# A change to a kernel

A Trainium2 kernel in raw Bass. Each change is traced through the code before it is run; then its result is given, and at the end why.

## The inputs

From the reference program:

~~~python
kernel_name = 'mk_macaron_d4_jaxref_r8_d0d5e8'
~~~

The reference program's inputs, by name, type and shape:

~~~text
L0_attn_src: float32 [16, 256, 128]
L0_attn_Wq: float32 [128, 128]
L0_attn_bq: float32 [128]
L0_attn_Wk: float32 [128, 128]
L0_attn_bk: float32 [128]
L0_attn_Wv: float32 [128, 128]
L0_attn_bv: float32 [128]
L0_attn_Wo: float32 [128, 128]
L0_attn_bo: float32 [128]
L0_ffn_wg: float32 [64, 128]
L0_ffn_shared_w1: float32 [768, 128]
L0_ffn_shared_w2: float32 [128, 384]
L0_ffn_expert_w1: float32 [64, 768, 128]
L0_ffn_expert_w2: float32 [64, 128, 384]
L1_attn_in_W: float32 [128, 128]
L1_attn_in_b: float32 [128]
L1_attn_log_dt: float32 [128]
L1_attn_C: float32 [128, 32, 2]
L1_attn_log_A_real: float32 [128, 32]
L1_attn_A_imag: float32 [128, 32]
L1_attn_D_skip: float32 [128]
L1_attn_glu_W: float32 [256, 128]
L1_attn_glu_b: float32 [256]
L1_attn_out_W: float32 [128, 128]
L1_attn_out_b: float32 [128]
L1_ffn_U1: float32 [128, 32]
L1_ffn_V1: float32 [32, 512]
L1_ffn_b1: float32 [512]
L1_ffn_U2: float32 [512, 32]
L1_ffn_V2: float32 [32, 128]
L1_ffn_b2: float32 [128]
L2_attn_Wq: float32 [128, 128]
L2_attn_Wk: float32 [128, 128]
L2_attn_Wv: float32 [128, 128]
L2_attn_Wo: float32 [128, 128]
L2_attn_global_token_indices: int32 [16]
L2_ffn_W1: float32 [512, 128]
L2_ffn_b1: float32 [512]
L2_ffn_W2: float32 [128, 512]
L2_ffn_b2: float32 [128]
L3_attn_ln_w: float32 [128]
L3_attn_ln_b: float32 [128]
L3_attn_in_proj_w: float32 [512, 128]
L3_attn_conv_w: float32 [256, 1, 4]
L3_attn_conv_b: float32 [256]
L3_attn_x_proj_w: float32 [40, 256]
L3_attn_dt_proj_w: float32 [256, 8]
L3_attn_dt_proj_b: float32 [256]
L3_attn_A_log: float32 [256, 16]
L3_attn_D: float32 [256]
L3_attn_out_proj_w: float32 [128, 256]
L3_ffn_qw: float32 [128, 128]
L3_ffn_qb: float32 [128]
L3_ffn_kw: float32 [128, 32]
L3_ffn_kb: float32 [32]
L3_ffn_vw: float32 [128, 32]
L3_ffn_vb: float32 [32]
L3_ffn_ow: float32 [128, 128]
L3_ffn_ob: float32 [128]
L3_ffn_gate_w: float32 [128, 8]
L3_ffn_w1: float32 [8, 128, 256]
L3_ffn_w2: float32 [8, 256, 128]
L3_ffn_norm1_w: float32 [128]
L3_ffn_norm2_w: float32 [128]
~~~

## The kernel

This version passes the check below. Parts that the changes do not touch are left out, as marked.

~~~python
from contextlib import ExitStack
import concourse.bass as bass
from concourse import mybir
F32 = mybir.dt.float32
BF16 = mybir.dt.bfloat16
U32 = mybir.dt.uint32
I32 = mybir.dt.int32
ALU = mybir.AluOpType
ACT = mybir.ActivationFunctionType
AX_X = mybir.AxisListType.X
P = 128
D = 128
TOKENS = 4096
SEQ = 256
TILES = TOKENS // P
TPG = 4
GROUPS = TILES // TPG
GT = TPG * P
LN_EPS = 1e-5
RMS_EPS = 1e-6
# ... lines 21 to 27 left out
class Phase:
    left = []
    def __init__(self, nc, name):
        self.nc, self.name, self.ctx, self.sems = nc, name, ExitStack(), []
# ... lines 32 to 37 left out
    def sb(self, name, shape, dt=F32):
        return self.ctx.enter_context(self.nc.sbuf_tensor(f"{self.name}_{name}", shape, dt))
    def bank(self, name, dt=F32):
        return self.ctx.enter_context(self.nc.psum_tensor(f"{self.name}_{name}", [P, 512], dt))
    def pair(self, name):
        return self.ctx.enter_context(self.nc.psum_tensor(f"{self.name}_{name}", [P, 1024], F32))
# ... lines 44 to 84 left out
def tiles4(x, g):
    return x[:, bass.ds(TPG * g, TPG), :]
# ... lines 87 to 94 left out
class Rsqrt:
    def __init__(self, ph, c, name, n, y=None):
        self.nc, self.mark = ph.nc, c.mark_g
        self.v, self.t = (ph.sb(f"{name}_{s}", [P, n]) for s in "vt")
        self.y = ph.sb(f"{name}_y", [P, n]) if y is None else y
        self.seeding, self.seeded, self.newton, self.solved = (
            ph.sem(f"{name}_{s}") for s in ("seeding", "seeded", "newton", "solved"))
    def dve(self, v, src, k, scale, eps):
        nc = self.nc
        nc.vector.tensor_scalar(self.v[:, :], src, scale, eps, ALU.mult, ALU.add).then_inc(self.seeding, 1)
        v.wait_ge(self.seeding, 2 * k + 1)
        nc.vector.tensor_scalar(self.t[:, :].bitcast(I32), self.v[:, :].bitcast(I32), 1, None,
                                ALU.logical_shift_right).then_inc(self.seeding, 1)
        v.wait_ge(self.seeding, 2 * k + 2)
        nc.vector.tensor_scalar(self.y[:, :].bitcast(I32), self.t[:, :].bitcast(I32), -1.0, float(0x5F3759DF),
                                ALU.mult, ALU.add).then_inc(self.seeded, 1)
# ... lines 111 to 124 left out
    def dve_newton(self, v, k=0):
# ... lines 126 to 137 left out
class Carried:
    def __init__(self, sb):
        self.mv, self.y = sb("carried_mv", [P, TILES, 2]), sb("carried_y", [P, TILES])
        self.roots, self.done = 0, frozenset()
# ... lines 142 to 145 left out
class Following:
    def __init__(self, ph, c, calls, roots):
        self.nc, self.c, self.calls, self.roots = ph.nc, c, calls, roots
        c.carried.roots, c.carried.done = roots, frozenset(t for call in calls for t in call)
        self.st = ph.sb("nx_st", [P, 2, len(calls[0]), 6])
        self.rsqrt = Rsqrt(ph, c, "nx", roots, y=c.carried.y[:, 0:roots])
        self.stats, self.moments = ph.sem("nx_stats"), ph.sem("nx_moments")
    def dve(self, v, n):
        per = len(self.calls[0])
        if n >= 2:
            v.wait_ge(self.moments, per * (n - 1))
        for j, t in enumerate(self.calls[n]):
            self.nc.vector.bn_stats(self.st[:, n % 2, j, :], self.c.x[:, t, :]).then_inc(self.stats, 1)
        if n:
            self.dve_moments(v, n - 1)
# ... lines 161 to 165 left out
    def dve_last(self, v):
        self.dve_moments(v, len(self.calls) - 1)
# ... lines 168 to 172 left out
class Norms:
    def __init__(self, ph, c, first_tiles):
        roots, done = c.carried.take()
        self.nc, self.x = ph.nc, c.x
        self.ready = roots > 0
        self.head = roots or first_tiles
        self.mv = c.carried.mv if roots else ph.sb("mv", [P, TILES, 2])
        self.y = c.carried.y if roots else ph.sb("ln_y", [P, TILES])
        self.todo = [t for t in range(self.head) if not roots], [t for t in range(self.head, TILES) if t not in done]
        self.rsqrt = [None if roots else Rsqrt(ph, c, "ln0", self.head, y=self.y[:, 0:self.head]),
                      Rsqrt(ph, c, "ln1", TILES - self.head, y=self.y[:, self.head:TILES])]
        self.st = ph.sb("st", [P, TILES, 6])
        self.stats, self.moments = ph.sem("stats"), ph.sem("moments")
# ... lines 186 to 219 left out
class Front:
    def __init__(self, ph, c, x, perm=None, norm=True, late=False):
        nc = ph.nc
        self.nc, self.c, self.x, self.norm, self.late = nc, c, x, norm, late
        self.perm = perm if perm is not None else c.ident
        self.xn = [ph.sb(f"xn{i}", [P, TPG, D]) for i in range(2)]
        self.xnT = [ph.sb(f"xnT{i}", [P, GT]) for i in range(2)]
        self.bank = ph.bank("front")
        self.norms = Norms(ph, c, TPG) if norm else None
        self.rows_ready = ph.sem("rows_ready")
        self.turned = ph.sem("turned")
        self.xnT_ready = ph.sem("xnT_ready")
    def dve(self, v, k, p):
        if self.norm:
            self.dve_rows(v, k, p)
            return
        if k >= 2:
            hold(v, self.c.mark_v, self.turned, k - 1)
        self.nc.vector.tensor_copy(self.xn[p][:, :, 0:D], tiles4(self.x, k)).then_inc(self.rows_ready, TPG)
# ... lines 239 to 338 left out
class Ternary:
    MAGIC = 1.5 * 2.0 ** 23
    MADE = 12
    def __init__(self, nc, ctx):
        self.nc, self.made = nc, False
        self.w1 = ctx.enter_context(nc.sbuf_tensor("ternary_w1", [P, 512], F32))
        self.w2 = ctx.enter_context(nc.sbuf_tensor("ternary_w2", [P, 4, D], F32))
    def within(self, ph):
        self.tmp, self.part, self.scale = ph.sb("t_tmp", [P, 512]), ph.sb("t_part", [P, 2]), ph.sb("t_scale", [P, 2])
        self.weights, self.steps, self.sums = (ph.sem(x) for x in ("t_weights", "t_steps", "t_sums"))
        self.made = True
    def sp(self, sp, w):
        for dst, src in ((self.w1, "L2_ffn_W1"), (self.w2, "L2_ffn_W2")):
# ... lines 352 to 391 left out
def lowrank_ffn(nc, c, name, w, cv=None):
    with Phase(nc, name) as ph:
        R = 32
# ... lines 395 to 401 left out
        pb, qb, ob = ph.bank("p"), ph.bank("q"), ph.bank("o")
# ... lines 403 to 411 left out
        def real(k):
            return 0 <= k < GROUPS
# ... lines 414 to 598 left out
            def group(at):
                if at(1):
                    gelu(at(1)[2], at(1)[1], (0, 1))
                if at(2):
                    fr.act(a, at(2)[2], at(2)[1])
                if at(1):
                    gelu(at(1)[2], at(1)[1], (2, 3))
# ... lines 606 to 631 left out
            def group(at):
                i, u, k = at(0)
                if at(1):
                    hidden(at(1)[2], at(1)[1], (0, 1))
                output(k, u, (0, 1))
                if at(2):
                    fr.pe(pe, at(2)[2], at(2)[1])
                if at(1):
                    hidden(at(1)[2], at(1)[1], (2, 3))
                output(k, u, (2, 3))
# ... lines 642 to 646 left out
            hidden(0, 0, range(4))
            stream(pe, GROUPS, 2, group)
class RoutingApart:
# ... lines 650 to 658 stand in the diff
        self.xT = [ph.sb(f"xT{i}", [P, GT]) for i in range(2)]
        self.read = [ph.sb(f"read{i}", [P, 2, TPG, E]) for i in range(2)]
        self.first_slot = ph.sb("first_slot", [P, E])
# ... lines 662 to 666 left out
        self.before = [ph.sb(f"before{i}", [P, TPG, E], BF16) for i in range(2)]
        (self.gate_in, self.consts, self.scaled, self.row_ready, self.fronted, self.xT_ready, self.made, self.copied,
         self.e_ready, self.steps, self.masked, self.before_ready, self.weighed, self.idx_ready, self.rows_free) = (
            ph.sem(n) for n in ("gate_in", "rconsts", "src_ready", "row_ready", "fronted", "xT_ready", "lr_made", "lr_copied",
                                "re_ready", "rsteps", "masked", "before_ready", "weighed", "idx_ready", "rows_free"))
        self.sent = [ph.sem(f"sent{i}") for i in range(2)]
        self.count = 0
        self.paced_until = TILES // 2
# ... lines 675 to 680 stand in the diff
    def passes(self, b):
        return sum(self.group(a, 5) is not None or self.ranked(a) is not None for a in range(b))
    def sp(self, sp, w):
        sp.dma_start(self.wg[:, :], w["L3_ffn_gate_w"]).then_inc(self.gate_in, 16)
    def pool_start(self, g):
        g.sem_inc(self.rows_free, self.DEPTH)
        self.last_slot = g.to_reg(SLOTS - 1)
    def pool_row(self, g, n):
        g.wait_ge(self.scaled, TPG * (n + 1))
        if n >= self.DEPTH:
            g.wait_ge(self.sent[n % 2], self.PER * ((n - self.DEPTH) // 2 + 1))
        self.nc.gpsimd.tensor_copy(self.row[n % self.DEPTH][:, :, 0:D], tiles4(self.source, n)).then_inc(self.row_ready, 1)
    def pool_begin(self, g, n):
        g.wait_ge(self.row_ready, n + 1)
        g.wait_ge(self.idx_ready, n + 1)
        if n == 0:
            g.wait_ge(self.m.rows_cleared, self.m.ROWS_CLEARED)
    def pool_tile(self, g, n, t):
        u = n % self.DEPTH
        for j in range(self.K):
            g.indirect_dma_start(out=self.m.rows, out_offset=bass.IndirectOffsetOnAxis(
                ap=self.idx[u][:, self.K * t + j:self.K * t + j + 1], axis=0), in_=self.row[u][:, t, :], in_offset=None,
                bounds_check=self.last_slot, oob_is_err=False).then_inc(self.sent[n % 2], 16)
    def pool_end(self, g, n):
        if n:
            g.wait_ge(self.sent[1 - n % 2], self.PER * ((n + 1) // 2))
            g.sem_inc(self.rows_free, 1)
    def tiles(self, b):
        new, old = self.ranked(b), self.ranked(b - 1)
# ... lines 710 to 714 left out
    def pool(self, g, b, step_done):
# ... lines 716 to 718 left out
        for k, (n, t) in enumerate(tiles):
            if t == 0:
                self.pool_begin(g, n)
            if b < self.paced_until:
                g.wait_ge(step_done, 16 * b + (7 + 5 * k if len(tiles) == 2 else 4 + 3 * k))
# ... lines 724 to 729 stand in the diff
        v.wait_ge(self.steps, self.count)
    def dve_start(self, v):
        self.nc.vector.tensor_scalar(self.first_slot[:, :], self.c.expert_id[:, 0:self.E], float(self.CAP), None, ALU.mult
# ... lines 733 to 736 left out
    def dve_copy(self, v, b):
        lg, rk = self.group(b, 5), self.ranked(b)
        if lg is None and rk is None:
            return
        k = self.passes(b)
        lo, hi = 0 if lg is not None else 1, 2 if rk is not None else 1
# ... lines 743 to 749 stand in the diff
        if n == 0:
            v.wait_ge(self.consts, 2)
        r3 = self.read[k % 2][:, 1, :, :]
# ... lines 753 to 760 left out
        V.tensor_copy(self.idx[n % self.DEPTH][:, :], self.slotf[:, :]).then_inc(self.idx_ready, 1)
    def dve_gates(self, v, n):
        V = self.nc.vector
        v.wait_ge(self.e_ready, n + 1)
        self.step(v, V.tensor_scalar(self.gates[:, :, :], self.gates[:, :, :], 1.0, None, ALU.add))
        self.step(v, V.reciprocal(self.gates[:, :, :], self.gates[:, :, :]))
        for t in range(TPG):
            ins = V.max(self.top[:, t, :], self.gates[:, t, :])
        self.step(v, ins)
        for t in range(TPG):
            ins = V.max_index(self.topi[:, t, :], self.top[:, t, :], self.gates[:, t, :])
        self.step(v, ins)
    def dve_choose(self, v, n):
        V, u, E, K = self.nc.vector, n % 2, self.E, self.K
# ... lines 775 to 790 left out
    def dve_weights(self, v, n):
        V, u, E = self.nc.vector, n % self.DEPTH, self.E
        self.step(v, V.tensor_reduce(self.total[:, :], self.top[:, :, 0:self.K], AX_X, ALU.add))
        self.step(v, V.tensor_scalar(self.total[:, :], self.total[:, :], 1e-6, None, ALU.add))
        self.step(v, V.reciprocal(self.total[:, :], self.total[:, :]))
        v.wait_ge(self.rows_free, n + 1)
        V.tensor_tensor(self.row[u][:, :, D:D + E], self.gates[:, :, :], self.spread(self.total[:, :]), ALU.mult
                        ).then_inc(self.weighed, 1)
        second = self.hot[n % 2][:, :, :].rearrange("p (t j) e -> p t j e", t=TPG)[:, :, 1, :]
        token = self.c.token_id[:, TPG * n:TPG * (n + 1)].unsqueeze(2).to_broadcast([P, TPG, E])
        V.scalar_tensor_tensor(self.row[u][:, :, D + E:], token, 2.0, second, ALU.mult, ALU.add)
    def dve(self, v, b, u):
        if u == 2 and self.ranked(b) is not None:
            self.dve_slots(v, b, self.ranked(b))
        if self.group(b, 5) is not None:
            if u == 3:
                self.dve_gates(v, self.group(b, 5))
            if u == 4:
# ... lines 809 to 819 stand in the diff
            k = self.passes(b)
            a.wait_ge(self.copied, k + 1)
            if n:
                a.wait_ge(self.weighed, n)
            self.nc.scalar.activation(self.gates[:, :, :], self.read[k % 2][:, 0, :, :], ACT.Exp, scale=-1.0
                                      ).then_inc(self.e_ready, 1)
# ... lines 826 to 852 stand in the diff
        if self.group(b, 5) is not None or self.ranked(b) is not None:
            pe.wait_ge(self.copied, self.passes(b + 1))
            if self.group(b, 4) is not None:
                self.pe_front(pe, self.group(b, 4))
        elif self.group(b, 4) is not None:
            pe.wait_ge(self.xT_ready, self.group(b, 4) + 1)
# ... lines 859 to 865 stand in the diff
    def __init__(self, ph, c, wq, wk, wv, wo, bq=None, bk=None, bv=None, bo=None, addend=None, kept=None):
        def ring(name, n, shape, dt=F32):
            return [ph.sb(f"{name}{i}", shape, dt) for i in range(n)]
        self.nc, self.c, self.ph = ph.nc, c, ph
# ... lines 870 to 887 left out
        self.eb = [ph.bank(f"e{i}") for i in range(3)]
        self.acc, self.pb = ph.bank("acc"), ph.bank("misc")
# ... lines 890 to 894 left out
        (self.s_done, self.mx_ready, self.mt_done, self.mt_ready, self.mx_in, self.e_done,
         self.p_ready, self.hidden, self.p_late, self.cut_g, self.pv_done, self.acc_read, self.t_done, self.rz_ready, self.on_ready, self.back_done,
         self.oT_ready, self.out_done, self.finished) = (
            ph.sem(s) for s in ("s_done", "mx_ready", "mt_done", "mt_ready", "mx_in", "e_done",
                                "p_ready", "hidden", "p_late", "cut_g", "pv_done", "acc_read", "t_done", "rz_ready", "on_ready", "back_done",
# ... lines 900 to 906 stand in the diff
                yield b, u
    def real(self, b):
        return 0 <= b < self.NB
    def inside(self, f):
        return 0 <= f < 16 * self.NB
    def early(self, f):
        return 0 <= f < 2 * self.LEAD
    def score_bank(self, f):
        return (self.sb_ + self.eb)[f % 6] if self.early(f) else self.sb_[f % 3]
    def late(self, f):
        return 16 * self.NB - 2 * self.LEAD <= f < 16 * self.NB
    def prob_bank(self, f):
        if not self.late(f):
            return self.eb[f % 3]
        t = f - (16 * self.NB - 2 * self.LEAD)
        return (self.sb_[(16 * self.NB + t) % 3] if t % 6 < 3 else self.eb[f % 3])
# ... lines 923 to 952 left out
    def pool_cut(self, g, f):
        if not self.on_vector(f):
            g.wait_ge(self.p_ready, f + 1 - self.by_vector(f))
# ... lines 956 to 1014 left out
    def dve_maxima(self, v, f):
# ... lines 1016 to 1025 left out
        else:
            if f >= 2:
                v.wait_ge(self.mx_ready, f - 1)
            for q in range(2):
                m = self.nc.vector.tensor_tensor_reduce(
                    out=self.junk[:, 2 * (f % 2) + q, :], in0=self.score_bank(f)[:, 2 * P * q:2 * P * q + 2 * P],
                    in1=self.addend[:, t, :], scale=1.0, scalar=-3e38, op0=ALU.add, op1=ALU.max,
                    accum_out=self.mx[n % 3][:, t, col + q:col + q + 1])
            m.then_inc(self.mx_ready, 1)
    def dve_values(self, v, n):
# ... lines 1036 to 1041 left out
        src = self.pb[:, 0:2 * P].rearrange("p (a q i d) -> p a q i d", q=2, i=4, d=8)
# ... lines 1043 to 1105 left out
    def act_rows(self, a, n):
# ... lines 1107 to 1109 left out
        self.nc.scalar.activation(self.xnT[:, :], self.pb[:, 0:2 * P], ACT.Copy).then_inc(self.xnT_ready, 1)
    def act_queries_keys(self, a, n):
# ... lines 1112 to 1117 left out
        if self.bk is None:
            nc.scalar.activation(qT, q, ACT.Copy, scale=s).then_inc(self.qkT_ready, 1)
            nc.scalar.activation(kT, k, ACT.Copy).then_inc(self.qkT_ready, 1)
        else:
            nc.scalar.activation(qT, q, ACT.Identity, bias=self.bq[:, 0:1], scale=s).then_inc(self.qkT_ready, 1)
# ... lines 1123 to 1133 left out
    def act_probs(self, a, f):
# ... lines 1135 to 1137 left out
        self.nc.scalar.activation(self.pT[f % self.NP][:, :], self.prob_bank(f)[:, :], ACT.Exp).then_inc(self.p_ready, 1)
    def act_sums(self, a, n):
# ... lines 1140 to 1142 left out
        self.nc.scalar.activation(self.oU[:, :], self.acc[:, :], ACT.Copy).then_inc(self.acc_read, 1)
    def act_back(self, a, n):
# ... lines 1145 to 1147 left out
        self.nc.scalar.activation(self.oT[:, :], self.pb[:, 0:2 * P], ACT.Copy).then_inc(self.oT_ready, 1)
    def act(self, a, more=None):
        for b, u in self.steps():
            if self.r and u == 2:
                self.r.act_front(a, b)
# ... lines 1153 to 1168 left out
            if 0 <= late < 16 * self.NB and self.on_vector(late):
                self.act_late_probs(a, late)
            if more:
# ... lines 1172 to 1177 stand in the diff
                                      start=True, stop=True, tile_position=(0, 32 * j), skip_group_check=True)
        return m
    def pe_rows(self, pe, n):
# ... lines 1181 to 1185 left out
        for t in range(2):
            m = self.nc.tensor.transpose(self.pb[:, t * P:(t + 1) * P], self.xn[n % 2][:, t, :], self.c.ident[:, :])
# ... lines 1188 to 1193 left out
    def pe_maxima(self, pe, n):
        pe.wait_ge(self.mx_ready, 16 * (n + 1))
        pe.wait_ge(self.qkT_ready, 2 * min(n + 3, self.NB))
        if n + 2 >= self.NB:
            pe.wait_ge(self.finished, n - 2)
        for t in range(2):
            m = self.nc.tensor.transpose(self.pb[0:16, t * P:(t + 1) * P], self.mx[n % 3][:, t, :], self.c.ident[:, :])
        m.then_inc(self.mt_done, 1)
    def pe_turn(self, pe, n):
        pe.wait_ge(self.acc_read, n + 1)
        pe.wait_ge(self.v_ready, min(n + 5, self.NB))
        pe.wait_ge(self.mt_ready, min(n + 3, self.NB))
        if n + 4 >= self.NB and n:
            pe.wait_ge(self.finished, n)
        for t in range(2):
            for r in range(2):
                m = self.nc.tensor.transpose(self.pb[:, (2 * t + r) * P:(2 * t + r + 1) * P],
# ... lines 1211 to 1243 left out
    def pe_probs(self, pe, f, q):
# ... lines 1245 to 1249 left out
        if q == 0 and 0 <= t < 3:
            pe.wait_ge(self.mx_ready, 16 * self.NB - 2 + t)
        elif q == 0 and f >= 3:
# ... lines 1253 to 1255 left out
            else:
                pe.wait_ge(self.p_ready, at + 1 - (self.by_vector(at) if self.kept is not None else 0))
# ... lines 1258 to 1265 left out
    def pe_weigh(self, pe, e, q):
        b, v = e // 8, e % 8 // 2
        kh, jj = v // 2, v % 2
        if q == 0:
            if self.kept is None:
                pe.wait_ge(self.p_ready, 2 * e + 4)
# ... lines 1272 to 1306 left out
    def pe(self, pe, weights, others=None):
        for b, u in self.steps():
# ... lines 1309 to 1317 left out
            elif u % 2 and self.inside(2 * (e - self.LAG)):
                for half in range(2):
# ... lines 1320 to 1332 stand in the diff
            if u == 4 and b == -3 and others:
                pe.wait_ge(*others)
            if u == 2 and self.real(b + 3):
# ... lines 1336 to 1342 left out
            elif self.kept is not None and b in (-2, -1):
# ... lines 1344 to 1350 left out
W_KZ = 383
class KernelParts:
    def __init__(self, ph):
        N, M = StateKernel.N, StateKernel.M
        self.sn, self.cs = (ph.sb(n, [P, N, M]) for n in ("sn", "cs"))
        self.pr, self.pi = (ph.sb(n, [P, N, 16]) for n in ("pr", "pi"))
        self.kk, self.dskip = ph.sb("kk", [P, W_KZ]), ph.sb("dskip", [P, 1])
class StateKernel:
# ... lines 1359 to 1364 left out
    def __init__(self, ph, w, kz, keep=None):
# ... lines 1366 to 1384 left out
    def sp_load(self, sp):
        for dst, src in ((self.ldt, "log_dt"), (self.cc, "C"), (self.lar, "log_A_real"), (self.ai, "A_imag"),
                         (self.dsk, "D_skip")):
            sp.dma_start(dst[:], self.w["L1_attn_" + src]).then_inc(self.loaded, 16)
# ... lines 1389 to 1520 left out
class Routing:
    E, K, CAP, F = 64, 8, 160, 3
    DEPTH = 8
# ... lines 1524 to 1527 left out
    PER = 16 * TPG * K
    def __init__(self, ph, c, m, front, logits, hidden, out, kept=GROUPS):
        E = self.E
# ... lines 1531 to 1534 left out
        self.row = [ph.sb(f"row{i}", [P, TPG, m.R]) for i in range(self.DEPTH)]
# ... lines 1536 to 1542 left out
        self.lg, self.gates, self.left, self.valid, self.key = (
            ph.sb(n, [P, TPG, E]) for n in ("lg", "gates", "left", "valid", "key"))
# ... lines 1545 to 1547 left out
        self.before = [ph.sb(f"before{i}", [P, TPG, E], BF16) for i in range(2)]
        self.xT = [ph.sb(f"xT{i}", [P, GT]) for i in range(kept)]
# ... lines 1550 to 1561 left out
        self.sent = ph.sem("sent")
# ... lines 1563 to 1567 left out
        for dst, src in ((self.w1, "L0_ffn_shared_w1"), (self.w2, "L0_ffn_shared_w2")):
# ... lines 1569 to 1596 left out
        before = 0 if n < self.KNOWN else self.PER * (n - self.KNOWN)
# ... lines 1598 to 1637 left out
    def dve_gates(self, v, n):
        v.wait_ge(self.e_ready, n + 1)
        self.step(v, self.nc.vector.tensor_reduce(self.mx[:, :], self.lg[:, :, :], AX_X, ALU.add))
        self.step(v, self.nc.vector.reciprocal(self.mx[:, :], self.mx[:, :]))
        self.step(v, self.nc.vector.tensor_tensor(self.gates[:, :, :], self.lg[:, :, :], self.spread(self.mx[:, :]), ALU.mult))
    def dve_choose(self, v, n):
# ... lines 1644 to 1661 left out
    def dve_weights(self, v, n):
        V, u, E = self.nc.vector, n % self.DEPTH, self.E
        self.step(v, V.tensor_reduce(self.total[:, :], self.top[:, :, :], AX_X, ALU.add))
        self.step(v, V.tensor_scalar(self.total[:, :], self.total[:, :], 2.0 ** -23, None, ALU.max))
        self.step(v, V.reciprocal(self.total[:, :], self.total[:, :]))
        V.tensor_tensor(self.row[u][:, :, D:D + E], self.gates[:, :, :], self.spread(self.total[:, :]), ALU.mult)
        V.tensor_copy(self.row[u][:, :, D + E:], self.c.token_id[:, TPG * n:TPG * (n + 1)].unsqueeze(2))
    def dve_slots(self, v, n):
        V, u, E = self.nc.vector, n % self.DEPTH, self.E
# ... lines 1671 to 1722 left out
    def act_front(self, a, n):
        a.wait_ge(self.fronted, n + 1)
        self.nc.scalar.activation(self.xT[n % len(self.xT)][:, :], self.front, ACT.Copy).then_inc(self.xT_ready, 1)
    def act_exp(self, a, n):
        a.wait_ge(self.l_ready, n + 1)
        self.nc.scalar.activation(self.lg[:, :, :], self.lg[:, :, :], ACT.Exp).then_inc(self.e_ready, 1)
# ... lines 1729 to 1735 left out
    def pe_front(self, pe, n):
        pe.wait_ge(self.rows_ready, TPG * (n + 1))
        if n >= 2:
            pe.wait_ge(self.rank_read, n - 1)
        for t in range(TPG):
            ins = self.nc.tensor.transpose(self.front[:, t * P:(t + 1) * P], self.row[n % self.DEPTH][:, t, 0:D],
                                           self.c.ident[:, :])
        ins.then_inc(self.fronted, 1)
# ... lines 1744 to 1785 left out
class BlockAttention:
    NB, DK, B = 16, 16, 64
    QK_IN, MX_IN, RING = 80, 16, 5
    def __init__(self, ph, c, wq, wk, wv, wo, bq, bk, bv, bo):
# ... lines 1790 to 1806 left out
        self.fb, self.pb = ph.bank("front"), ph.bank("back")
# ... lines 1808 to 1820 left out
    def real(self, b):
        return 0 <= b < self.NB
# ... lines 1823 to 1840 left out
    def group(self, b, first):
        g, odd = divmod(b - first, 2)
        return g if not odd and 0 <= g < GROUPS else None
# ... lines 1844 to 2039 left out
    def pe_strips(self, n, which):
        B = self.B
# ... lines 2042 to 2100 left out
    def pe_weigh(self, pe, n):
        B = self.B
# ... lines 2103 to 2175 left out
        at = BlockAttention(ph, c, wq, wk, wv, wo, bqs, bk, bv[:, :, :].rearrange("p t d -> p (t d)"), bo)
        at.r = Routing(ph, c, m, *at.acc, (at.strip[0:2], at.strip[2:4]), (at.fb, at.pb))
# ... lines 2178 to 2212 left out
class WindowMask:
    HALF, NG = 32, 16
    STEPS = 5 + NG + 2 * 7
    def __init__(self, nc, ctx):
        self.nc, self.made = nc, False
        self.addend = ctx.enter_context(nc.sbuf_tensor("addend", [P, 2, SEQ], F32))
        self.kept = ctx.enter_context(nc.sbuf_tensor("kept", [P, 2, SEQ], I32))
# ... lines 2220 to 2268 left out
        at = FullAttention(ph, c, wq, wk, wv, wo, addend=mask.addend, kept=mask.kept)
# ... lines 2270 to 2308 left out
class Mixture:
    def __init__(self, nc, ctx, name, E):
        self.apart = E == 8
        self.E, self.R = E, D + (2 * E if self.apart else E + 1)
# ... lines 2313 to 2319 left out
        self.rows_cleared, self.tables_cleared = (
            ctx.enter_context(nc.semaphore(f"{name}_{n}_cleared")) for n in ("rows", "tables"))
# ... lines 2322 to 2429 left out
class Matrices:
    def __init__(self, ph, w1, w2, C1, KC, places):
        self.w1, self.w2, self.places = w1, w2, places
        self.t1 = [ph.sb(f"w1_{i}", [P, C1 * P]) for i in range(places)]
        self.t2 = [ph.sb(f"w2_{i}", [P, KC, D]) for i in range(places)]
        self.loaded = [ph.sem(f"loaded{i}") for i in range(places)]
# ... lines 2436 to 2444 left out
def experts(nc, c, name, w, m, mats, E, C1, KC, A, gated, sub=SUB, U=4, unroll=None, kernel=None):
    rows, tables, apart = m.rows, m.tables, m.apart
    with Phase(nc, name) as ph:
        R = m.R
        S = A * sub
        units = SLOTS // S
        PER = units // E
# ... lines 2452 to 2454 left out
        row = [ph.sb(f"row{i}", [sub, A, R]) for i in range(U)]
# ... lines 2456 to 2610 left out
def combine(nc, c, name, tables):
    with Phase(nc, name) as ph:
        DEPTH = 4
# ... lines 2614 to 2638 left out
        def _(v):
            def sums(i, u, k):
# ... lines 2641 to 2664 left out
def combine_normed(nc, c, name, m, source, norm, w, out=None):
    with Phase(nc, name) as ph:
        HALF = GROUPS // 2
        both = [ph.sb(f"both{k}", [P, TPG, 2, D]) for k in range(GROUPS)]
        s01 = [ph.sb(f"s01{i}", [P, TPG, D]) for i in range(2)]
        sq, ss = ph.sb("sq", [P, 2, TPG, D]), [ph.sb(f"ss{h}", [P, HALF * TPG]) for h in range(2)]
        nw = ph.sb("nw", [P, D])
        rms = [Rsqrt(ph, c, f"rms{h}", HALF * TPG) for h in range(2)]
        loaded = [ph.sem(f"loaded{k}") for k in range(GROUPS)]
        weights, added, summed, squared, scaled, weighed = (
            ph.sem(s) for s in ("weights", "added", "summed", "squared", "scaled", "weighed"))
# ... lines 2676 to 2691 left out
        def _(a):
            for k in range(GROUPS):
                a.wait_ge(summed, k + 1)
                if k >= 2:
                    a.wait_ge(squared, k - 1)
                for t in range(TPG):
                    n = TPG * (k % HALF) + t
                    ins = nc.scalar.activation(sq[:, k % 2, t, :], source[:, TPG * k + t, :], ACT.Square,
                                               accum_out=ss[k // HALF][:, n:n + 1])
                ins.then_inc(squared, 1)
            for k in range(GROUPS):
                if k % HALF == 0:
                    a.wait_ge(rms[k // HALF].solved, 1)
                    a.wait_ge(squared, GROUPS)
                for t in range(TPG):
                    n = TPG * (k % HALF) + t
                    ins = nc.scalar.activation(source[:, TPG * k + t, :], source[:, TPG * k + t, :], ACT.Copy,
                                               scale=rms[k // HALF].y[:, n:n + 1])
# ... lines 2710 to 2715 left out
        def _(v):
            def root(h):
                v.wait_ge(squared, HALF * (h + 1))
# ... lines 2719 to 2756 left out
def gqa_moe(nc, c, name, w, out=None):
    m = c.mixtures[name]
    with ExitStack() as ctx:
        src = ctx.enter_context(nc.sbuf_tensor(name + "_src", [P, TILES, D], F32))
        with Phase(nc, name + "m") as outer:
            mats = Matrices(outer, w["L3_ffn_w1"], w["L3_ffn_w2"], 2, 2, 8)
            grouped_attention(nc, c, name + "a", w, src, m, mats)
            experts(nc, c, name + "e", w, m, mats, 8, 2, 2, 2, False, sub=P, U=10, unroll=20)
        combine_normed(nc, c, name + "c", m, src, "L3_ffn_norm2_w", w, out)
def grouped_attention(nc, c, name, w, src, m, mats):
    with Phase(nc, name) as ph:
        wq, wk, wv, wo = (ph.sb(s, [P, D]) for s in ("wq", "wk", "wv", "wo"))
        bq, bqs, bk = ph.sb("bq", [P, 1]), ph.sb("bqs", [P, 1]), ph.sb("bk", [P, 1])
# ... lines 2770 to 2784 stand in the diff
                sp.dma_start(dst[:], w["L3_ffn_" + s]).then_inc(weights, 16)
            for dst, s in ((wv, "vw"), (wo, "ow")):
                sp.dma_start(dst[:], w["L3_ffn_" + s]).then_inc(others, 16)
# ... lines 2788 to 2795 left out
        def _(g):
# ... lines 2797 to 2799 left out
            at.r.pool_start(g)
            def more(b):
                if at.real(b - 2) and b - 2 < LATE:
# ... lines 2803 to 2808 stand in the diff
        def _(v):
            def scale_bias():
                v.wait_ge(weights, 64)
                nc.vector.tensor_scalar(bqs[:, :], bq[:, :], at.DK ** -0.5, None, ALU.mult).then_inc(ready, 1)
            def finish(v, n, o):
                if n >= 2:
                    v.wait_ge(squared, n - 1)
                v.wait_ge(at.xb_ready, n + 1)
                nc.vector.tensor_tensor(sg[n % 2][:, :, :], o, at.xb[n % at.NX][:, :, :],
# ... lines 2818 to 2851 stand in the diff
                    a.wait_ge(weights, 64)
                    a.wait_ge(ready, 1)
# ... lines 2854 to 2862 stand in the diff
    def __init__(self, ph, kz):
        self.nc, self.kz = ph.nc, kz
        self.top = [ph.sb(f"top{i}", [P, self.CH, SEQ]) for i in range(self.RING)]
        self.loaded = [ph.sem(f"loaded{i}") for i in range(self.CHUNKS)]
# ... lines 2867 to 2869 left out
    def load(self, sp, s):
        src = self.kz[self.CH * s:self.CH * s + self.CH, 0:1]
        src = bass.AP(tensor=src.tensor, offset=src.offset, ap=[[1, P], [W_KZ, self.CH], [1, SEQ]])
        sp.dma_start(self.top[s % self.RING][:, :, :], src).then_inc(self.loaded[s], 16)
# ... lines 2874 to 2907 left out
def s4d_input(nc, c, name, w, cv):
    with Phase(nc, name) as ph:
# ... lines 2910 to 2916 left out
        def _(sp):
            sp.dma_start(win[:, :], w["L1_attn_in_W"]).then_inc(weights, 16)
            for dst, src in ((bin_, "in_b"), (bo, "out_b")):
                sp.dma_start(dst[:, :], w["L1_attn_" + src][0, :].partition_broadcast(P)).then_inc(weights, 16)
# ... lines 2921 to 2975 left out
def s4d_mix(nc, c, name, w, cv):
    with Phase(nc, name) as ph:
        wg, wo, bg = ph.sb("wg", [P, 2 * D]), ph.sb("wo", [P, D]), ph.sb("bg", [P, 2])
        yb = [ph.bank(f"y{i}") for i in range(2)]
        DEPTH = 4
        ys = [ph.sb(f"ys{i}", [P, 4, P]) for i in range(DEPTH)]
        sg, vT = ([ph.sb(f"{n}{i}", [P, GT]) for i in range(2)] for n in ("sg", "vT"))
# ... lines 2983 to 3096 left out
def mamba(nc, c, name, w):
    c.carried.take()
    with Phase(nc, name + "m") as ph:
        CC, N, RK = 2, 16, 8
        STEPS = GROUPS * N
        SPG = GT // SEQ
# ... lines 3103 to 3235 left out
        def _(a):
            A = nc.scalar
            def rows(k, tiles=range(TPG)):
                part = min(k, 1)
                lo, hi = spans[part]
# ... lines 3241 to 3243 left out
                for t in [TPG * k + i for i in tiles]:
                    at = hi - lo + t - lo
                    A.activation(xn[k % 2][:, t % TPG, :], c.x[:, t, :], ACT.Identity, bias=shift2[:, t:t + 1],
                                 scale=rs[part].y[:, at:at + 1]).then_inc(rows_ready, 1)
# ... lines 3248 to 3251 left out
            def residual(k, tiles=range(TPG)):
                a.wait_ge(rows_ready, TPG * (k + 1))
                for t in [TPG * k + i for i in tiles]:
                    m = A.activation(c.x[:, t, :], c.x[:, t, :], ACT.Identity, bias=shift[:, t:t + 1],
                                     scale=gain[:, t:t + 1])
                if TPG - 1 in tiles:
                    m.then_inc(x_ready, 1)
            def read_xz(k, j):
                a.wait_ge(xz_done, 4 * k + j + 1)
                bank = mb[:, :] if k else first_xz[j]
                if j < CC:
                    dst, src = xpad[j][:, :, 3:], bank.rearrange("p (s l) -> p s l", s=SPG)
                else:
                    dst, src = zs[j - CC][k % 2][:, :], mb[:, :]
# ... lines 3266 to 3383 left out
        def _(v):
            V = nc.vector
            def statistics(part):
                lo, hi = spans[part]
# ... lines 3388 to 3610 left out
def program(nc, w, out, which=range(11)):
    Phase.left = []
    with ExitStack() as ctx:
        c = Consts()
        def sb(name, shape, dt=F32):
            return ctx.enter_context(nc.sbuf_tensor(name, shape, dt))
        c.x = sb("x_state", [P, TILES, D])
        c.ident, c.mirror, c.ones = (sb(n, [P, P]) for n in ("ident", "mirror", "ones"))
        c.mark_v, c.mark_g, c.mark_a, c.mark_p = (
            ctx.enter_context(nc.semaphore(f"mark_{n}")) for n in ("vector", "gpsimd", "scalar", "tensor"))
        c.below_b, c.ones_b = sb("below_b", [P, P], BF16), sb("ones_b", [P, P], BF16)
# ... lines 3622 to 3626 left out
        for s, name, E in ((0, "l0f1", 64), (1, "l0f2", 64), (8, "l3f1", 8), (10, "l3f2", 8)):
# ... lines 3628 to 3711 left out
~~~

## The check

Each version is built for the chip and then run in the instruction-level simulator with its race detector on. The run must end, and the outputs must be finite and agree with the reference within bounds. A version can fail by a data race, a semaphore race, a deadlock, NaN or inf, wrong values, a read of memory that it has not written, or a refusal by the build. The simulator fills memory that was never written with NaN and refuses most reads of bytes that still belong to an earlier tile.

## Change 1, to the kernel above

~~~diff
--- before.py
+++ after.py
@@ -650,9 +650,10 @@
     E, K, CAP = 8, 2, 1280
     DEPTH, LATE = 4, 4
     PER = 16 * TPG * K
-    def __init__(self, ph, c, m, source, bank):
+    def __init__(self, ph, c, m, source, bank, last_banks, last_front):
         E, K = self.E, self.K
         self.nc, self.c, self.m, self.source, self.bank = ph.nc, c, m, source, bank
+        self.last_banks, self.last_front = last_banks, last_front
         self.wg = ph.sb("wg", [P, E])
         self.row = [ph.sb(f"row{i}", [P, TPG, m.R]) for i in range(self.DEPTH)]
         self.idx = [ph.sb(f"idx{i}", [P, TPG * K], U32) for i in range(self.DEPTH)]
@@ -675,6 +676,10 @@
     def group(self, b, first):
         g, odd = divmod(b - first, 2)
         return g if not odd and 0 <= g < GROUPS else None
+    def pass_bank(self, b):
+        return self.bank if b < self.LAST else self.last_banks[b % 2]
+    def front_bank(self, n):
+        return self.bank if n < GROUPS - 2 else self.last_front
     def ranked(self, b):
         early, late = self.group(b, 7), self.group(b, 6)
         return early if early is not None and early < self.LATE else late if late is not None and late >= self.LATE else None
@@ -724,6 +729,12 @@
             self.pool_tile(g, n, t)
             if t == TPG - 1:
                 self.pool_end(g, n)
+    def pool_last(self, g):
+        for n in (GROUPS - 2, GROUPS - 1):
+            self.pool_begin(g, n)
+            for t in range(TPG):
+                self.pool_tile(g, n, t)
+            self.pool_end(g, n)
     def step(self, v, ins):
         self.count += 1
         ins.then_inc(self.steps, 1)
@@ -743,7 +754,7 @@
         n = TPG * self.E
         v.wait_ge(self.made, k + 1)
         self.nc.vector.tensor_copy(self.read[k % 2][:, lo:hi, :, :].rearrange("p x t e -> p (x t e)"),
-                                   self.bank[:, lo * n:hi * n]).then_inc(self.copied, 1)
+                                   self.pass_bank(b)[:, lo * n:hi * n]).then_inc(self.copied, 1)
     def dve_slots(self, v, b, n):
         V, k, E, K = self.nc.vector, self.passes(b), self.E, self.K
         v.wait_ge(self.copied, k + 1)
@@ -809,11 +820,36 @@
                 self.dve_choose(v, self.group(b, 5))
             if u == 6:
                 self.dve_weights(v, self.group(b, 5))
+        if b == self.LAST and u == 3:
+            self.dve_copy(v, b + 1)
+        if b == self.LAST and u == 5:
+            self.dve_gates(v, GROUPS - 2)
+    def dve_last(self, v, source_rows):
+        b, n = self.LAST + 1, GROUPS - 1
+        self.dve_choose(v, n - 1)
+        self.dve_weights(v, n - 1)
+        self.dve_copy(v, b + 1)
+        self.dve_slots(v, b + 1, n - 1)
+        source_rows()
+        self.dve_copy(v, b + 2)
+        self.dve_gates(v, n)
+        self.dve_choose(v, n)
+        self.dve_weights(v, n)
+        self.dve_copy(v, b + 3)
+        self.dve_slots(v, b + 3, n)
     def act_front(self, a, b):
         n = self.group(b, 4)
         if n is not None:
             a.wait_ge(self.fronted, n + 1)
-            self.nc.scalar.activation(self.xT[n % 2][:, :], self.bank[:, :], ACT.Copy).then_inc(self.xT_ready, 1)
+            self.nc.scalar.activation(self.xT[n % 2][:, :], self.front_bank(n)[:, :], ACT.Copy).then_inc(self.xT_ready, 1)
+    def act_last(self, a):
+        n, b = GROUPS - 1, self.LAST + 2
+        self.act_front(a, b)
+        a.wait_ge(self.sent[n % 2], self.PER * ((n - self.DEPTH) // 2 + 1))
+        a.wait_ge(self.row_ready, n)
+        self.nc.scalar.activation(self.row[n % self.DEPTH][:, :, 0:D], tiles4(self.source, n), ACT.Copy
+                                  ).then_inc(self.row_ready, 1)
+        self.act_exp(a, b + 1)
     def act_exp(self, a, b):
         n = self.group(b, 5)
         if n is not None:
@@ -826,27 +862,29 @@
     def pe_front(self, pe, n):
         pe.wait_ge(self.scaled, TPG * (n + 1))
         for t in range(TPG):
-            ins = self.nc.tensor.transpose(self.bank[:, t * P:(t + 1) * P], self.source[:, TPG * n + t, :], self.c.ident[:, :])
+            ins = self.nc.tensor.transpose(self.front_bank(n)[:, t * P:(t + 1) * P], self.source[:, TPG * n + t, :],
+                                           self.c.ident[:, :])
         ins.then_inc(self.fronted, 1)
-    def pe_choose(self, pe, lg, rk):
+    def pe_choose(self, pe, b):
+        lg, rk, bank = self.group(b, 5), self.ranked(b), self.pass_bank(b)
         w = TPG * self.E
         if lg is not None:
             if lg == 0:
                 pe.wait_ge(self.gate_in, 16)
             pe.wait_ge(self.xT_ready, lg + 1)
             for t in range(TPG):
-                ins = self.nc.tensor.matmul(self.bank[:, t * self.E:(t + 1) * self.E], self.xT[lg % 2][:, t * P:(t + 1) * P],
+                ins = self.nc.tensor.matmul(bank[:, t * self.E:(t + 1) * self.E], self.xT[lg % 2][:, t * P:(t + 1) * P],
                                             self.wg[:, :], start=True, stop=True)
         if rk is not None:
             pe.wait_ge(self.before_ready, rk + 1)
-            self.nc.tensor.matmul(self.bank[:, w:2 * w], self.c.ones_b[:, :],
+            self.nc.tensor.matmul(bank[:, w:2 * w], self.c.ones_b[:, :],
                                   self.before[rk % 2][:, :, :].rearrange("p t e -> p (t e)"), start=True, stop=False)
-            ins = self.nc.tensor.matmul(self.bank[:, w:2 * w], self.c.below_b[:, :],
+            ins = self.nc.tensor.matmul(bank[:, w:2 * w], self.c.below_b[:, :],
                                         self.mask[:, :, :].rearrange("p t e -> p (t e)"), start=False, stop=True)
         ins.then_inc(self.made, 1)
     def pe(self, pe, b):
         if self.group(b, 5) is not None or self.ranked(b) is not None:
-            self.pe_choose(pe, self.group(b, 5), self.ranked(b))
+            self.pe_choose(pe, b)
         elif self.group(b, 4) is not None:
             self.pe_front(pe, self.group(b, 4))
     def pe_read(self, pe, b):
@@ -859,7 +897,16 @@
     def pe_turned(self, pe, b):
         if self.ranked(b) is not None and self.group(b, 4) is not None:
             pe.wait_ge(self.xT_ready, self.group(b, 4) + 1)
-    AFTER = 5
+    def pe_last(self, pe):
+        b = self.LAST + 1
+        pe.wait_ge(self.copied, self.passes(b))
+        self.pe_choose(pe, b + 1)
+        self.pe_front(pe, GROUPS - 1)
+        pe.wait_ge(self.copied, self.passes(b + 1))
+        self.pe_choose(pe, b + 2)
+        pe.wait_ge(self.copied, self.passes(b + 2))
+        self.pe_choose(pe, b + 3)
+    LAST = 16
 class FullAttention:
     NB, SUBS, LEAD, NX = 16, 8, 14, 7
     DK = 8
@@ -900,7 +947,7 @@
                                 "oT_ready", "out_done", "finished"))
     r = None
     def blocks(self):
-        return range(-4, self.NB + (self.r.AFTER if self.r else 1))
+        return range(-4, self.NB + 1)
     def steps(self):
         for b in self.blocks():
             for u in range(self.SUBS):
@@ -1172,6 +1219,8 @@
                 more(b, u)
             if self.r and u == 2:
                 self.r.act_exp(a, b)
+            if self.r and (b, u) == (self.NB, 3):
+                self.r.act_exp(a, b + 1)
     def by_quarters(self, columns, lhsT, rhs):
         for j in range(4):
             m = self.nc.tensor.matmul(self.pb[32 * j:32 * j + 32, columns], lhsT[:, 32 * j:32 * j + 32], rhs,
@@ -1320,13 +1369,19 @@
                     self.pe_weigh(pe, e - self.LAG, half)
             if u == 0 and self.real(b + 3):
                 self.pe_rows(pe, b + 3)
-            if self.r and u == 1 and b >= 4:
+            if self.r and (b, u) == (self.NB, 1):
+                pe.wait_ge(self.p_ready, 16 * self.NB)
+                self.r.pe_front(pe, GROUPS - 2)
+                self.r.pe_choose(pe, b)
+            elif self.r and u == 1 and b >= 4:
                 pe.wait_ge(self.xnT_ready, min(b + 4, self.NB))
                 pe.wait_ge(self.finished, min(b - 1, self.NB))
                 self.r.pe(pe, b)
-            if self.r and u == 2:
+            if self.r and (b, u) == (self.NB, 2):
+                self.r.pe_choose(pe, b + 1)
+            elif self.r and u == 2:
                 self.r.pe_read(pe, b)
-            if self.r and u == 3:
+            if self.r and u == 3 and b < self.NB:
                 self.r.pe_turned(pe, b)
             if u == 2 and b == -3:
                 pe.wait_ge(*weights)
@@ -2770,15 +2825,13 @@
         bv, bo, nw = ph.sb("bv", [P, 2, D]), ph.sb("bo", [P, D]), ph.sb("nw", [P, D])
         at = FullAttention(ph, c, wq, wk, wv, wo, bq=bqs, bk=bk, bv=bv[:, :, :].rearrange("p t d -> p (t d)"), bo=bo)
         sg = [ph.sb(f"sg{i}", [P, 2, D]) for i in range(2)]
-        sq, ss = ph.sb("sq", [P, 2, D]), ph.sb("ss", [P, 2])
-        rms = [Rsqrt(ph, c, n, 2) for n in ("rms", "rms_late")]
+        sq, ss, ss_late = ph.sb("sq", [P, 2, D]), ph.sb("ss", [P, 2]), ph.sb("ss_late", [P, 4])
+        rms = [Rsqrt(ph, c, n, k) for n, k in (("rms", 2), ("rms_late", 4))]
         LATE = at.NB - 2
-        at.r = RoutingApart(ph, c, m, src, at.pb)
+        at.r = RoutingApart(ph, c, m, src, at.pb, at.eb[0:2], at.eb[2])
         weights, others, ready, squared = (ph.sem(n) for n in ("weights", "others", "ready", "squared"))
         OTHERS = 96
         block = ph.block(drained=False)
-        def of(n):
-            return (rms[0], n) if n < LATE else (rms[1], n - LATE)
         @block.sync
         def _(sp):
             for dst, s in ((bq, "qb"), (bk, "kb"), (wq, "qw"), (wk, "kw")):
@@ -2803,6 +2856,7 @@
                     rms[0].pool(g, b - 2)
                 at.r.pool(g, b, at.e_done)
             at.pool(g, more)
+            at.r.pool_last(g)
             for n in range(2):
                 g.wait_ge(at.r.sent[n], at.r.PER * (GROUPS // 2))
         @block.vector
@@ -2818,34 +2872,38 @@
                                         ALU.add).then_inc(at.finished, 1)
             def root(n):
                 v.wait_ge(squared, n + 1)
-                r, k = of(n)
-                r.dve(v, ss[:, :], k, 1.0 / D, RMS_EPS)
-                if n >= LATE:
-                    r.dve_newton(v, k)
-            def scale(n):
-                r, k = of(n)
-                v.wait_ge(r.solved, k + 1)
+                rms[0].dve(v, ss[:, :], n, 1.0 / D, RMS_EPS)
+            def scale(n, y):
                 for t in range(2):
                     nc.vector.scalar_tensor_tensor(out=src[:, 2 * n + t:2 * n + t + 1, :],
-                                                   in0=sg[n % 2][:, t:t + 1, :], scalar=r.y[:, t:t + 1],
+                                                   in0=sg[n % 2][:, t:t + 1, :], scalar=y[:, t:t + 1],
                                                    in1=nw[:, :].unsqueeze(1), op0=ALU.mult, op1=ALU.mult
                                                    ).then_inc(at.r.scaled, 1)
+            def last_rows():
+                v.wait_ge(squared, at.NB)
+                rms[1].dve(v, ss_late[:, :], 0, 1.0 / D, RMS_EPS)
+                rms[1].dve_newton(v)
+                v.wait_ge(rms[1].solved, 1)
+                for k in range(2):
+                    scale(LATE + k, rms[1].y[:, 2 * k:2 * k + 2])
             def more(b, u):
-                if u == 1 and at.real(b - 2):
+                if u == 1 and 0 <= b - 2 < LATE:
                     root(b - 2)
-                if u == 5 and at.real(b - 2):
-                    scale(b - 2)
+                if u == 5 and 0 <= b - 2 < LATE:
+                    v.wait_ge(rms[0].solved, b - 1)
+                    scale(b - 2, rms[0].y)
             at.r.dve_start(v)
             at.dve(v, finish, more, scale_bias)
+            at.r.dve_last(v, last_rows)
         @block.scalar
         def _(a):
             def squares(n):
                 a.wait_ge(at.finished, n + 1)
-                if n:
-                    r, k = of(n - 1)
-                    a.wait_ge(r.seeded, k + 1)
+                if 0 < n < LATE:
+                    a.wait_ge(rms[0].seeded, n)
+                sums = ss[:, :] if n < LATE else ss_late[:, 2 * (n - LATE):2 * (n - LATE) + 2]
                 for t in range(2):
-                    m = nc.scalar.activation(sq[:, t, :], sg[n % 2][:, t, :], ACT.Square, accum_out=ss[:, t:t + 1])
+                    m = nc.scalar.activation(sq[:, t, :], sg[n % 2][:, t, :], ACT.Square, accum_out=sums[:, t:t + 1])
                 m.then_inc(squared, 1)
             def more(b, u):
                 if (b, u) == (-3, 0):
@@ -2854,9 +2912,12 @@
                 if u == 0 and at.real(b - 2):
                     squares(b - 2)
             at.act(a, more)
+            squares(at.NB - 1)
+            at.r.act_last(a)
         @block.tensor
         def _(pe):
             at.pe(pe, (weights, 64), (others, OTHERS))
+            at.r.pe_last(pe)
 class Convolution:
     CH, RING = 8, 12
     CHUNKS = D // CH
~~~

### Trace

1. Hunks in order.
- `RoutingApart.__init__`: takes `last_banks` (`eb[0:2]`) and `last_front` (`eb[2]`).
- `pass_bank`, `front_bank`: passes from b=16 go to `last_banks[b % 2]`; fronts 6 and 7 go to `eb[2]`.
- `pool_last`: groups 6 and 7 sent after the loop.
- `dve_copy` takes `pass_bank(b)`; `dve` gains copy(17) at (16,3) and gates(6) at (16,5); `dve_last` is new.
- `act_front`, `act_last`: new front bank; ACT writes row 7.
- `pe_front`, `pe_choose`, `pe_last`: new banks and tail.
- `blocks()` now ends at b=16 instead of 20; `act` and `pe` get special steps at b=16.
- `grouped_attention`: `ss_late` [P,4], a 4-wide `rms_late`, `last_rows`, `squares(15)` after the loop, extra tail calls.

2. Schedule numbers. `group(b,4)` gives n=6 at 16 and n=7 at 18. `group(b,5)` gives 6 at 17 and 7 at 19. `ranked` gives 0..3 at 7,9,11,13 and 4..7 at 14,16,18,20. Passes fall at 5,7,9,11,13,14,15,16,17,18,19,20, so `passes(16)`=7, `passes(17)`=8, `passes(18)`=9, `passes(19)`=10, `passes(20)`=11.

3. Do `eb` banks still hold probabilities at (16,1)? The late range is f=228..255; f=251 uses `eb[2]`, f=250 `eb[1]`, and f=255 (t=27, t%6=3) `eb[0]`. PE waits `p_ready` for 256, and ACT increments it once per f, after its read. Every earlier read is over before PE writes `eb`. The wait could hang only if ACT issues f=255 after its (16,2) `act_front`. The pacing `16 * b + 13` on `e_done` places block b's probabilities in block b, so f=255 falls near (15,7). The exact ACT step is left out.

4. PE at b=16. `pe_front(6)` waits `scaled` 28; tiles of n=0..13 give 28 by (15,5). `pe_choose(16)`: rk=5, `before_ready` 6, bank `eb[0]`, made becomes 8. At (16,2) `pe_choose(17)`: lg=6, `xT_ready` 7 from ACT's (16,2) front, bank `eb[1]`, made 9. `ranked(17)` is None, and `ins` is set by the lg branch.

5. The removed PE waits on `finished`, `xnT_ready` and `copied` at b=16: did they guard `pb`? The routing no longer touches `pb` there. Its last use is pass 15, and `pe_read` at (15,2) waits `copied` 7. `pe_turn(15)` waits `finished` 15 itself. The attention's tail has `pb` to itself.

6. DVE at b=16. Copy(17) waits made 9, reads `eb[1]` and writes `read[0]` part 0. The old reader of that part is ACT's exp of group 5, and `dve_gates(5)` waited for `e_ready` 6. Copied becomes 9. ACT at (16,3) `act_exp(17)` needs copied 9 and weighed 6; both come. Gates(6) at (16,5) needs `e_ready` 7. The chain PE (16,1), ACT (16,2), PE (16,2), DVE (16,3), ACT (16,3), DVE (16,5) runs forward and has no cycle among the printed waits.

7. `dve_last` against `pe_last`. PE waits copied 8, then choose(18) with `before_ready` 7 goes into `eb[0]`, whose reader was copy(16), the eighth. DVE: choose(6), weights(6), copy(18) on made 10, slots(6) on copied 10. Then `last_rows` brings `scaled` to 32, PE's front(7) enters `eb[2]`, whose reader ACT was covered by `xT_ready` 7. PE waits copied 9, then `xT_ready` 8, choose(19) into `eb[1]`, made 11. Copy(19) gives copied 11, and ACT's exp(19) needs 11 and weighed 7. Choose(7) then gives `before_ready` 8; PE had waited copied 10, and choose(20) enters `eb[0]`. Copy(20) needs made 12. Every count is met, and no bank has two users at once.

8. Single buffer `mask`: choose(6) rewrites what pass 16 read, after copy(16) waited made 8. Choose(7) comes after copy(18) waited made 10. `before[1]` was read by pass 16, also finished. `xT[1]` rewritten by front(7) was read by pass 15, before the PE transposes that ACT waits for.

9. Norm tail. `squares(14)` and `squares(15)` use columns 0:2 and 2:4 of `ss_late`, and `last_rows` waits squared 16. `scale` then takes y columns 0:2 and 2:4. Finish(15) writes `sg[1]` after scale(13) at (15,5), and `sg[0]` still holds n=14. All four sums are written before the 4-wide root reads them.

10. `sq` is one buffer, and the wait on `seeded` is gone for n≥14. Is squares(15) ordered after squares(14)? Finish(15) waits only squared 14. However, `act_back(15)` follows `pe_turn(15)`, which waits `finished` 15. Its `oT_ready` leads through PE's output to finish(15), on which squares(15) waits. The Trainium skill's TensorE page says ScalarE is strict FIFO, and the code relies on a last increment covering earlier instructions in pairs. `act_back(15)` should lie after (16,0), where squares(14) sits; its exact step is left out. For squares(14) after squares(13), `act_back(14)` plays the same part.

11. Rows. Row 7 (slot 3) by ACT waits `sent[1]` ≥ 128*((7-4)//2+1)=256, groups 1 and 3. Can group 5 fill that count? `pool_end(4)` waits the same 256 before group 5 begins, so no. `row_ready` 8 is raised after a wait for 7, so the two writers' increments are ordered. The source tiles are covered through `fronted` 8 and `scaled` 32. The DVE part of the slot waits `rows_free` 8, from `pool_end(4)`.

12. Pool. Does group 5 finish by b=16, and is row 6 made at b=16? `tiles` and the start of `pool` are left out. In the earlier version group 7 began at b=20, the last block, so `tiles` must emit all four tiles in one block at least there; `paced_until` 16 suggests the same from b=16. If `tiles(16)` gave two only, `pool_end(6)` would wait for 384 on `sent[1]` for ever. Row 6's `scaled` count of 28 is available at b=16, and ACT's wait for `row_ready` 7 fits that. This cannot be closed from printed lines.

13. Pool end counts: `pool_end(6)` waits 3*128 on `sent[1]`, `pool_end(7)` 4*128 on `sent[0]`, final waits 512 each. They agree if group 5 is whole.

14. Operands: ACT copies fp32 from SBUF to SBUF and from PSUM to SBUF, and DVE reads PSUM; all are allowed. SBUF growth is tens of bytes per partition.

15. Weighing. No printed line shows a fault. The open places are `tiles(16)` and the step of row 6, where a mistake would be a deadlock; next comes the reuse of `sq`. The riskiest new access is PE's writing of `eb[0..2]` from (16,1) on, closed by `pe.wait_ge(self.p_ready, 16 * self.NB)`. The forecast is a pass.

Verdict before the run: it passes the check (chance of passing: 80 in 100).

### Result

The version passed the check. It also gave the right result on a Trainium2 chip.

## Why change 1 passed

A near version failed with a data race:

~~~text
PsumBankConflict: PSUM bank conflict (core 0): PE WRITE(l3f1a_e1) and the earlier DVE READ(l3f1a_e1) both use PSUM bank 4, partitions 0-31, and nothing orders them: the earlier instruction is DVE instruction #4249 and engine PE is only synchronized with DVE instructions through #4248.
Prior Instruction I-20846 : DVE TensorCopy wait:S[l3f1a_lr_made]>=8 out=[dt.float32@l3f1a_read1_set+32:[[64, 128], [1, 32]]] in=[dt.float32@l3f1a_e1_set+32:[[512, 128], [1, 32]]]  update:S[l3f1a_lr_copied]++1
[cut]
~~~

From that version to this one:

~~~diff
--- before.py
+++ after.py
@@ -651,8 +651,8 @@
     DEPTH, LATE = 4, 4
     PER = 16 * TPG * K
-    def __init__(self, ph, c, m, source, bank, last_bank, last_front):
+    def __init__(self, ph, c, m, source, bank, last_banks, last_front):
         E, K = self.E, self.K
         self.nc, self.c, self.m, self.source, self.bank = ph.nc, c, m, source, bank
-        self.last_bank, self.last_front = last_bank, last_front
+        self.last_banks, self.last_front = last_banks, last_front
         self.wg = ph.sb("wg", [P, E])
         self.row = [ph.sb(f"row{i}", [P, TPG, m.R]) for i in range(self.DEPTH)]
@@ -678,5 +678,5 @@
         return g if not odd and 0 <= g < GROUPS else None
     def pass_bank(self, b):
-        return self.bank if b < self.LAST else self.last_bank
+        return self.bank if b < self.LAST else self.last_banks[b % 2]
     def front_bank(self, n):
         return self.bank if n < GROUPS - 2 else self.last_front
@@ -2829,5 +2829,5 @@
         rms = [Rsqrt(ph, c, n, k) for n, k in (("rms", 2), ("rms_late", 4))]
         LATE = at.NB - 2
-        at.r = RoutingApart(ph, c, m, src, at.pb, at.eb[1], at.eb[2])
+        at.r = RoutingApart(ph, c, m, src, at.pb, at.eb[0:2], at.eb[2])
         weights, others, ready, squared = (ph.sem(n) for n in ("weights", "others", "ready", "squared"))
         OTHERS = 96
~~~

Three PSUM banks serve the routing tail, and the tightest handover is between passes 16 and 17. At (16,1) PE runs `self.r.pe_choose(pe, b)`. At (16,2) it runs `self.r.pe_choose(pe, b + 1)` in place of `pe_read`, whose `pe.wait_ge(self.copied, self.passes(b + 1))` would have waited for copied 8. Pass 17 waits only for `xT_ready` 7, an ACT count that does not depend on DVE's copy of pass 16. What keeps it right is `self.last_banks[b % 2]` with `at.eb[0:2]`: pass 16 uses `eb[0]`, pass 17 `eb[1]`.

The near version gave both passes `at.eb[1]`. Its message shows that copy: a DVE read of `l3f1a_e1_set+32` into `read1` after `lr_made` >= 8, so `passes(16)` = 7. It conflicts with an unordered PE write of the same bank, likely the first matmul of pass 17. The columns differ (0 to 31 against 32 to 63), but the message and the skill's PSUM page both count by bank and partition quadrant.

Later reuse is ordered by `copied`: 8 before pass 18 in `eb[0]`, 9 before pass 19 in `eb[1]`, 10 before pass 20 in `eb[0]`. The earlier probabilities leave through `pe.wait_ge(self.p_ready, 16 * self.NB)`.

The trace in hindsight. The forecast was right. Steps 4 and 7 decided it: they place passes 16 and 17 in different banks and count every later reuse. The weak spot is step 5, which tests the removed `copied` wait only against `pb`. At (16,2) that wait would also have ordered copy(16) before pass 17, and only the alternating banks replace it. Step 15 accordingly names the probability handover as riskiest and passes over this one. Step 3 (where ACT reads f=255), step 10 (the place of `act_back`) and step 12 (`tiles(16)`, row 6) rested on left-out lines. The pass shows no deadlock there and no race on `sq` in the simulator.

To carry over. When a change drops a wait for a copy out of PSUM and moves the matmul passes to other banks, list for each pass its bank and the last wait that covers that bank's previous reader. Count by bank and quadrant, since disjoint columns do not help.
